# A change to a kernel

A Trainium2 kernel in raw Bass. Each change is traced through the code before it is run; then its result is given, and at the end why.

## The inputs

From the reference program:

~~~python
kernel_name = 'mk_prb_d1_jaxref_r8_c2dca7'
_drawn_inputs = setup_inputs
def setup_inputs(seed: int=0):
    np.random.seed(seed)
    _w = jnp.asarray
    def _L0_attn_setup():
        import math
        import jax, jax.numpy as jnp
        import numpy as np
        B, S, D, H = (1, 256, 256, 16)
        HD = D // H
        SCALE = HD ** (-0.5)
        EPS = 1e-05
        def _layernorm(y, w, b):
            mu = jnp.mean(y, -1, keepdims=True)
            var = jnp.mean((y - mu) ** 2, -1, keepdims=True)
            return (y - mu) * jax.lax.rsqrt(var + EPS) * w + b
        key = jax.random.key(seed)
        ks = jax.random.split(key, 8)
        std = D ** (-0.5)
        return {'x': jax.random.normal(ks[0], (B, S, D), jnp.float32), 'wq': jax.random.normal(ks[1], (D, D), jnp.float32) * std, 'wk': jax.random.normal(ks[2], (D, D), jnp.float32) * std, 'wv': jax.random.normal(ks[3], (D, D), jnp.float32) * std, 'wg': jax.random.normal(ks[4], (D, D), jnp.float32) * std, 'wo': jax.random.normal(ks[5], (D, D), jnp.float32) * std, 'ln_w': jnp.ones((D,), jnp.float32), 'ln_b': jnp.zeros((D,), jnp.float32)}
    _L0_attn_in = _L0_attn_setup()
    def _L0_ffn_setup():
        import jax, jax.numpy as jnp
        import numpy as np
        B, S, H = (1, 64, 256)
        I = 192
        E = 32
        K = 4
        SCALE = 1.8
        key = jax.random.key(seed)
        ks = jax.random.split(key, 9)
        init = lambda k, shape: jax.random.normal(k, shape, jnp.float32) * (1.0 / np.sqrt(shape[-1]))
        return {'x': jax.random.normal(ks[0], (B, S, H), jnp.float32), 'router_w': init(ks[1], (E, H)), 'router_b': jnp.zeros((E,), jnp.float32), 'gate_w': init(ks[2], (E, I, H)), 'up_w': init(ks[3], (E, I, H)), 'down_w': init(ks[4], (E, H, I)), 'shared_gate_w': init(ks[5], (I, H)), 'shared_up_w': init(ks[6], (I, H)), 'shared_down_w': init(ks[7], (H, I))}
    _L0_ffn_in = _L0_ffn_setup()
    _d = {'L0_attn_x': _L0_attn_in['x'], 'L0_attn_wq': _L0_attn_in['wq'], 'L0_attn_wk': _L0_attn_in['wk'], 'L0_attn_wv': _L0_attn_in['wv'], 'L0_attn_wg': _L0_attn_in['wg'], 'L0_attn_wo': _L0_attn_in['wo'], 'L0_attn_ln_w': _L0_attn_in['ln_w'], 'L0_attn_ln_b': _L0_attn_in['ln_b'], 'L0_ffn_router_w': _L0_ffn_in['router_w'], 'L0_ffn_router_b': _L0_ffn_in['router_b'], 'L0_ffn_gate_w': _L0_ffn_in['gate_w'], 'L0_ffn_up_w': _L0_ffn_in['up_w'], 'L0_ffn_down_w': _L0_ffn_in['down_w'], 'L0_ffn_shared_gate_w': _L0_ffn_in['shared_gate_w'], 'L0_ffn_shared_up_w': _L0_ffn_in['shared_up_w'], 'L0_ffn_shared_down_w': _L0_ffn_in['shared_down_w']}
    _x0 = _d['L0_attn_x']
    _d['L0_attn_x'] = jax.random.normal(jax.random.fold_in(jax.random.key(seed), 1), (2, 512, 256), dtype=_x0.dtype)
    del _x0
    return _d
def setup_inputs(seed=0):
    import zlib
    import numpy as np
    out = dict(_drawn_inputs(seed))
    spreads = {'L0_attn_ln_w': (1.0, 0.2), 'L0_attn_ln_b': (0.0, 0.1), 'L0_ffn_router_b': (0.0, 0.1)}
    factors = {}
    for name, (base, spread) in spreads.items():
        noise = np.random.default_rng([zlib.crc32(name.encode()), seed]).standard_normal(out[name].shape)
        drawn = base * np.exp(spread * noise) if base else spread * noise
        out[name] = jnp.asarray(drawn.astype(out[name].dtype))
    for name, factor in factors.items():
        out[name] = (out[name] * factor).astype(out[name].dtype)
    return out
~~~

## The kernel

This version passes the check below. Parts that the changes do not touch are left out, as marked.

~~~python
from contextlib import ExitStack
import numpy as np
import concourse.bass as bass
from concourse import mybir
F32 = mybir.dt.float32
BF16 = mybir.dt.bfloat16
U32 = mybir.dt.uint32
I32 = mybir.dt.int32
ALU = mybir.AluOpType
ACT = mybir.ActivationFunctionType
AX_X = mybir.AxisListType.X
P = 128
BATCH, SEQ, D = 2, 512, 256
TOK = BATCH * SEQ
NT = TOK // P
CPB = SEQ // P
KT = D // P
# ... lines 18 to 20 left out
EPS = 1e-5
E, TOPK, I = 32, 4, 192
I2 = I - P
RSCALE = 1.8
ROWS = TOK * TOPK
NA = NT * TOPK
# ... lines 27 to 39 left out
MAX_O = (TOPK * (TOK - P) // SUB) // SUBS
NB = E + MAX_O
O_BASE = (4, 7, 10, 13)
RING = 8
AHEAD = 4
YRING = 4
T_RANK, T_INVERT, T_EXPERT = 2, 6, 6
HOT_STEPS = {(3, "y"): 5, (4, "tok"): 5, (4, "z"): 6, (4, "y"): 6, (5, "tok"): 5, (5, "z"): 5}
HOT_PARTS = 2
DVE_PARTS = (((0, 0, D), (1, 0, D)), ((2, 0, D), (3, 0, D)), ((4, 0, D // 2), (4, D // 2, D)))
PE_TILES = (5, 6, 7)
# ... lines 51 to 62 stand in the diff
C_LT = C_TK + NA
C_EB = C_LT + P
C_ED = C_EB + E
C_END = C_ED + E
# ... lines 67 to 69 left out
def constants():
    gammas = (1.0 - np.exp(np.linspace(np.log(1 / 32), np.log(1 / 64), H)).astype(np.float32)).astype(np.float64)
    i = np.arange(P)
    c = np.zeros((P, C_END))
    c[:, C_ID:C_ID + P] = np.eye(P)
    c[:, C_BM:C_BM + P] = i[:, None] // HD == i[None, :] // HD
    for g in range(KT):
        row_gamma = gammas[HG * g + i // HD]
        c[:, C_QD + g * P:C_QD + (g + 1) * P] = SCALE * row_gamma[:, None] ** (i[None, :] + 1)
        c[:, C_GC + g] = row_gamma ** P
    c[:, C_KD:C_KD + H] = gammas[None, :] ** (P - 1 - i[:, None])
    for par in range(2):
        c[:, C_PM + par] = i // HD % 2 == par
    c[:, C_IO:C_IO + P] = i[None, :]
    c[:, C_PI] = i
    c[:, C_FILL] = ROWS + P + i
    for t in range(NT):
        for k in range(TOPK):
            c[:, C_TK + t * TOPK + k] = 1 + k * NT + t
# ... lines 89 to 118 left out
def build(nc, x, consts, decay, w_router, w_qkvg, w_out, lnwb, rbias, w_exp, w_ovf2, w_shared, xn_rows, xnt_rows, y_rows, out):
    with ExitStack() as ctx:
        def sb(name, shape, dt=F32):
            return ctx.enter_context(nc.sbuf_tensor(name, shape, dt))
        def sem(name):
            return ctx.enter_context(nc.semaphore(name))
        w_mem = sb("w_mem", [P, PAIRS * PW + SUBS * OW])
# ... lines 126 to 130 left out
        def early(*shape, dt=F32):
            n = int(np.prod(shape)) * mybir.dt.size(dt) // 4
            ap = arena[:, used[0]:used[0] + n]
            used[0] += n
            assert used[0] <= arena.shape[1]
            if dt != F32:
                ap = ap.bitcast(dt)
            if len(shape) == 2:
                ap = ap.rearrange("p (a b) -> p a b", a=shape[0])
            return ap
# ... lines 141 to 143 left out
        cst = sb("cst", [P, C_END])
# ... lines 145 to 154 left out
        topi = early(NT, 8, dt=U32)
        topf = early(NT, TOPK)
# ... lines 157 to 202 left out
        wo = early(KT, D)
        lnw = early(D)
# ... lines 205 to 215 stand in the diff
        yn = early(2, D)
        z1 = early(D)
# ... lines 218 to 228 left out
        mask_half = y_mem[:, 0:NT * E].bitcast(BF16).rearrange("p (t k e) -> p t k e", t=NT, k=TOPK // 2)
# ... lines 230 to 248 left out
        diag = w_early[:, NA * D:NA * D + len(PE_TILES) * TOPK * P].rearrange("p (a b) -> p a b", b=P)
        back = w_early[:, 0:NA * D].rearrange("p (t k d) -> p t k d", t=NT, k=TOPK)
# ... lines 251 to 254 left out
        ps_xt, ps_gu, ps_dn, ps_og, ps_ot = [ps_qk, ps_vg], [ps_s0, ps_s1], [ps_sg, ps_tr], ps_y, ps_po
        ps_sa, ps_sc, ps_sd = ps_xt, ps_gu, [ps_dn, [ps_og, ps_ot]]
# ... lines 257 to 262 stand in the diff
        wvg_in = sem("wvg_in")
        d_in = sem("d_in")
        dve_step = sem("dve_step")
        pool_seq = sem("pool_seq")
# ... lines 267 to 286 left out
        mo_sb = sem("mo_sb")
        nm_sb = sem("nm_sb")
        vg_ps = sem("vg_ps")
        vg_sb = sem("vg_sb")
# ... lines 291 to 305 left out
        yn_sb = sem("yn_sb")
        z_sb = sem("z_sb")
# ... lines 308 to 327 left out
        eid_sb = sem("eid_sb")
        codes_in = sem("codes_in")
        pool_go = sem("pool_go")
        tok_in = [sem(f"tok_in{i}") for i in range(RING)]
# ... lines 332 to 368 left out
        def states_before(t):
            return sum(1 for u in range(t) if u % CPB < CPB - 1)
        def state_reads(t):
            return sum(1 for u in range(t + 1) if u % CPB > 0)
# ... lines 373 to 377 left out
        def later_rounds(eng, body):
            eng.wait_ge(eid_sb, 1)
# ... lines 380 to 388 left out
        def _(sp):
            def tokens_in(u):
                s = slice(2 * u, 2 * u + 2)
                sp.dma_start(x_sb[:, s, :], x_v[:, s, :]).then_inc(x_in[u], 16)
            tokens_in(0)
            sp.dma_start(wqkvg[:, :, 0:2 * D], w_qkvg[:, :, 0:2 * D]).then_inc(wqk_in, 16)
            sp.dma_start(wqkvg[:, :, 2 * D:4 * D], w_qkvg[:, :, 2 * D:4 * D]).then_inc(wvg_in, 16)
# ... lines 396 to 401 stand in the diff
            for half in range(2):
                s = slice(half * NT // 2, (half + 1) * NT // 2)
                sp.wait_ge(xn_done, (half + 1) * NT // 2)
                sp.dma_start(xn_rows.rearrange("(t p) d -> p t d", p=P)[:, s, :], xn[:, s, :]).then_inc(xn_out, 16)
            sp.wait_ge(xnT_sb, NT // 2)
            sp.dma_start(xnt_rows, xnT[:, :, :].rearrange("p g n -> p (g n)")).then_inc(xnt_out, 16)
            def pairs_in(p, n):
                sp.dma_start(w_mem[:, p * PW:(p + n) * PW], w_exp[:, p * PW:(p + n) * PW]).then_inc(we_in[p + n - 1], 16)
            def overflow_in(first, signal):
                for j in range(SUBS):
                    e = sp.value_load(eid_row[0:1, bass.ds(first + j, 1)], min_val=0, max_val=E - 1)
                    sp.dma_start(o_mem[I2:P, j * OW + XW:(j + 1) * OW], w_ovf2[bass.ds(e * I2, I2), :]).then_inc(signal, 16)
            for p in range(0, EARLY, BATCH_IN):
                if p + BATCH_IN == EARLY:
                    sp.wait_ge(xnT_ps, NT // 2)
                    sp.wait_ge(xn_out, 32)
                pairs_in(p, BATCH_IN)
            sp.wait_ge(eid_sb, 1)
            sp.wait_ge(qk_ps, NT)
# ... lines 421 to 426 stand in the diff
                sp.wait_ge(we_in[p - 2 if p > EARLY else p - 1], 16)
                pairs_in(p, 1)
            sp.wait_ge(we_in[PAIRS - 1], 16)
            sp.wait_ge(res_sb, NT)
            for j in range(STATIC_O):
                need(sp, od_ps, j)
                overflow_in(SUBS * j, wo_in[j])
                if j == 0:
                    sp.dma_start(ws_mem[:, :], w_shared).then_inc(ws_in, 16)
            sp.wait_ge(xt_ps, len(X_ORDER))
            sp.dma_start(xg_mem[:, :], xnt_rows).then_inc(xnt_in, 16)
            def later(q):
                sp.wait_ge(l_idx, q + 1)
                overflow_in(SUBS * STATIC_O + SUBS * q, l_w)
            later_rounds(sp, later)
            for w in range(YRING):
                sp.wait_ge(sent[w], 16 * SENT[w])
            sp.wait_ge(l_end, 1)
            y_v = y_rows.rearrange("(k t p) d -> t p k d", t=NT, p=P)
            for t in range(NT):
                sp.dma_start(back[:, t], y_v[t]).then_inc(back_in[t], 16)
            for t in range(NT):
                if t in PE_TILES:
                    sp.wait_ge(sadd_sb, t + 1)
                else:
                    sp.wait_ge(tot_sb[t], sum(n == t for pair in DVE_PARTS for n, _, _ in pair))
                sp.dma_start(out_v[:, t, :], x_sb[:, t, :]).then_inc(out_done, 16)
# ... lines 454 to 460 stand in the diff
            act.dma_start(rb[:, :], rbias.partition_broadcast(P)).then_inc(r_in, 16)
            def take_features(u):
# ... lines 463 to 465 left out
            def take_queries_keys(t):
                act.wait_ge(qk_ps, t + 1)
                if t == 0:
                    act.wait_ge(c_in, 16)
                for par in range(2):
                    nc.scalar.activation(qeo[:, t % 2, par * KT * P:(par + 1) * KT * P], ps_qk[:, 0:KT * P], ACT.Copy,
                                         scale=cst[:, C_PM + par:C_PM + par + 1]).then_inc(q_ready, 1)
                nc.scalar.copy(qk[:, t % 2, :], ps_qk[:, :]).then_inc(qk_sb, 1)
# ... lines 474 to 485 left out
            def take_values_gate(t):
                act.wait_ge(vg_ps, t + 1)
                nc.scalar.copy(v[:, t % 2, :], ps_vg[:, 0:D]).then_inc(vg_sb, 1)
                if t >= 3:
                    act.wait_ge(z_sb, t - 2)
                nc.scalar.activation(gate[:, t % 3, :], ps_vg[:, D:2 * D], ACT.Silu).then_inc(vg_sb, 1)
            def take_transposed(t):
                act.wait_ge(trb_ps, t + 1)
                nc.scalar.copy(zT[:, :], ps_po[:, D:2 * D]).then_inc(trb_sb, 1)
            def take_outputs(t):
                act.wait_ge(y_ps, t + 1)
                nc.scalar.copy(yT[:, :], ps_y[:, 0:D]).then_inc(yt_sb, 1)
            def take_output_tokens(t):
                act.wait_ge(yt_ps, t + 1)
                nc.scalar.copy(ytok[:, t % 2, :], ps_y[:, D:2 * D]).then_inc(ytok_sb, 1)
            def normalise_output(t):
                act.wait_ge(nm_sb, t + 1)
                if t >= 2:
                    act.wait_ge(z_sb, t - 1)
                nc.scalar.activation(yn[:, t % 2, :], ytok[:, t % 2, :], ACT.Identity, scale=yrstd[:, t % 2:t % 2 + 1],
                                     bias=shift_y[:, t % 2:t % 2 + 1]).then_inc(yn_sb, 1)
            def take_pair_tokens(p):
                act.wait_ge(xt_ps, X_AT["P", 2 * p] + 1)
                need(act, gu_ps, 2 * (p - 1))
                nc.scalar.copy(xbT[:, p % 2, :], ps_xt[p % 2][:, :]).then_inc(xt_sb, 1)
# ... lines 511 to 513 left out
            def gate_unit(n):
                act.wait_ge(gu_ps, n + 1)
                gu, c = ps_gu[n % 2], slice(2 * P, 3 * P)
                nc.scalar.activation(silA[:, n % 2, :], gu[:, 0:P], ACT.Silu).then_inc(sil_sb, 1)
                nc.scalar.activation(silC[0:I2, n % 2, :], gu[I2:P, c], ACT.Silu).then_inc(sil_sb, 1)
# ... lines 519 to 529 left out
            def copies(s, half):
                for b, base in enumerate(O_BASE):
                    when = [(base - 1, 1), (base, 0), (base, 0), (base, 1)]
                    for j in range(SUBS):
                        if when[j] == (s, half):
                            if b == 0 and j == 0:
                                act.wait_ge(eid_sb, 1)
                                act.wait_ge(o_ps, NT)
                                for p in range(PAIRS):
                                    act.wait_ge(we_in[landed_with(p)], 16)
                            copy_static(b, j)
# ... lines 541 to 551 stand in the diff
                if s in O_BASE:
                    take_overflow_tokens(O_BASE.index(s))
                copies(s, 0)
                if s < PAIRS:
                    gate_unit(2 * s + 1)
                if s == 0:
                    normalise_output(NT - 1)
# ... lines 559 to 561 left out
                    gate_overflow(osil_sb)
# ... lines 563 to 598 stand in the diff
                    take_transposed(NT - 1)
# ... lines 600 to 614 left out
            def diagonals(i):
                for k in range(TOPK):
                    a = PE_TILES[i] * TOPK + k
                    nc.scalar.activation(diag[:, i * TOPK + k, :], ident, ACT.Copy, scale=rw[:, a:a + 1]).then_inc(diag_sb, 1)
# ... lines 619 to 624 left out
        def _(pool):
            steps = [0]
            def step(ins):
                steps[0] += 1
                ins.then_inc(pool_seq, 1)
                pool.wait_ge(pool_seq, steps[0])
            def decay_queries(t):
                pool.wait_ge(qk_sb, t + 1)
                nc.gpsimd.tensor_tensor(qd[:, t % 2, :], qk[:, t % 2, 0:KT * P], cst[:, C_QD:C_QD + KT * P], ALU.mult
                                        ).then_inc(qd_ready, 1)
# ... lines 635 to 644 stand in the diff
                if t == 0:
                    pool.wait_ge(w_in, 48)
                step(nc.gpsimd.tensor_tensor(z1[:, :], yn[:, t % 2, :], lnw[:, :], ALU.mult))
                step(nc.gpsimd.tensor_tensor(z1[:, :], z1[:, :], lnb[:, :], ALU.add))
                pool.wait_ge(vg_sb, 2 * (t + 1))
                nc.gpsimd.tensor_tensor(z[:, t % 2, :], z1[:, :], gate[:, t % 3, :], ALU.mult).then_inc(z_sb, 1)
            def column(b):
                return b[1] if b[0] == "P" else E + b[1]
            def gather(k):
                if k == 0:
                    pool.wait_ge(codes_in, 1)
                    pool.wait_ge(xn_out, 32)
                if k >= RING:
                    pool.wait_ge(xt_ps, x_done(k - RING))
                pool.sem_inc(pool_go, 1)
                c = column(SEQ_X[k])
                nc.gpsimd.indirect_dma_start(
                    xg[:, k % RING, :], None, xn_rows, bass.IndirectOffsetOnAxis(ap=codes[:, c, 0:1], axis=0),
                ).then_inc(tok_in[k % RING], 16)
# ... lines 664 to 671 left out
            def spread_values(t):
                pool.wait_ge(vg_sb, 2 * (t + 1))
# ... lines 674 to 681 left out
            step(nc.gpsimd.memset(minus_half[:, :], -0.5))
            def token_scale(i, s):
                pool.wait_ge(mom_sb, i + 1)
                nc.gpsimd.tensor_tensor(rstd[:, s], var_eps[:, s], minus_half[:, s], ALU.pow).then_inc(pow_sb, 1)
            token_scale(0, slice(0, 2))
# ... lines 687 to 693 stand in the diff
            for t in range(NT):
                if t == T_INVERT:
                    gather(0)
                    gather(1)
# ... lines 698 to 703 stand in the diff
                    output_scale(t - 1)
                if t == T_INVERT:
                    gather(2)
# ... lines 707 to 719 stand in the diff
                if k + RING + AHEAD < len(SEQ_X):
                    gather(k + RING + AHEAD)
# ... lines 722 to 736 left out
        def _(dve):
            steps = [0]
            def step(ins):
                steps[0] += 1
                ins.then_inc(dve_step, 1)
                dve.wait_ge(dve_step, steps[0])
            def refine(i, s):
                y, a, h = rstd[:, s], newton[:, s], half_v[:, s]
                dve.wait_ge(pow_sb, i + 1)
                step(nc.vector.tensor_tensor(a, y, y, ALU.mult))
                step(nc.vector.tensor_tensor(a, a, h, ALU.mult))
                step(nc.vector.scalar_tensor_tensor(y, a, 1.5, y, ALU.add, ALU.mult))
# ... lines 749 to 754 left out
            def normalise(t):
                nc.vector.tensor_scalar(xn[:, t, :], x_sb[:, t, :], mv[:, t, 0:1], rstd[:, t:t + 1],
                                        ALU.subtract, ALU.mult).then_inc(xn_done, 1)
            def scale_moments(s):
                nc.vector.tensor_scalar(var_eps[:, s], mv[:, s, 1], EPS, None, ALU.add)
                nc.vector.tensor_scalar(half_v[:, s], mv[:, s, 1], EPS, -0.5, ALU.add, ALU.mult).then_inc(mom_sb, 1)
# ... lines 761 to 778 left out
            def take_logits():
                dve.wait_ge(lg_ps, 1)
                dve.wait_ge(r_in, 32)
                for h in range(2):
                    ins = nc.vector.tensor_tensor(
                        logits[:, :, :].rearrange("p (j h) e -> p j h e", h=2)[:, :, h],
                        ps_vg[:, (2 + h) * P:(3 + h) * P].rearrange("p (j e) -> p j e", e=E),
                        rb[:, :].unsqueeze(1).broadcast_to([P, NT // 2, E]), ALU.add)
                ins.then_inc(lg_sb, 1)
            def choose_experts():
# ... lines 789 to 792 left out
                for t in range(NT):
                    last = nc.vector.max_index(topi[:, t, :], top[:, t, :], logits[:, t, :])
# ... lines 795 to 802 stand in the diff
            def mark_choices():
                by_k = chosen[:, :, :].rearrange("p (t k) e -> p t k e", k=TOPK)
                step(nc.vector.tensor_tensor(mask_half[:, :, :, :], by_k[:, :, 0:2], by_k[:, :, 2:4], ALU.add))
                nc.vector.tensor_tensor(mask[:, :, :], mask_half[:, :, 0], mask_half[:, :, 1], ALU.add).then_inc(mask_sb, 1)
            def weigh_choices():
# ... lines 808 to 810 left out
                nc.vector.scalar_tensor_tensor(rw[:, :].rearrange("p (t k) -> p t k", k=TOPK), ex[:, :, :], RSCALE,
                                               exs[:, :].unsqueeze(2).broadcast_to([P, NT, TOPK]), ALU.mult, ALU.mult)
            def take_ranks():
                dve.wait_ge(rank_ps, 1)
                r = ps_qk[:, D:2 * D].rearrange("p (t e) -> p t e", t=NT)
                nc.vector.tensor_tensor(ranks[:, :, :], r, cst[:, C_EB:C_EB + E].unsqueeze(1).broadcast_to([P, NT, E]),
                                        ALU.add)
# ... lines 818 to 824 stand in the diff
                step(nc.vector.tensor_copy(nsub[:, :], over_i[:, :]))
                dve.wait_ge(pool_cst, 1)
                step(nc.vector.tensor_tensor_scan(ends[:, :], ones_e[:, :], nsub[:, :], 0.0, ALU.mult, ALU.add))
# ... lines 828 to 836 stand in the diff
                    ranks[:, :, :].unsqueeze(2).broadcast_to([P, NT, TOPK, E]), ALU.mult))
# ... lines 838 to 845 left out
            def one_hot_positions(part):
                a = slice(part * NA // HOT_PARTS, (part + 1) * NA // HOT_PARTS)
                dve.wait_ge(abs_sb, a.stop)
                nc.vector.tensor_scalar(pos_hot[:, a, :], pos_hot[:, a, :], 0.0, None, ALU.is_equal).then_inc(pos_hot_sb, 1)
            def one_hot_blocks():
                step(nc.vector.tensor_tensor(blk_hot[:, :, :], cst[:, C_IO:C_IO + NB].unsqueeze(1).broadcast_to([P, NA, NB]),
                                             blk_f[:, :].unsqueeze(2).broadcast_to([P, NA, NB]), ALU.is_equal))
            def code_blocks():
                step(nc.vector.tensor_tensor(blk_code[:, :, 0:NB], blk_hot[:, :, :],
                                             cst[:, C_TK:C_TK + NA].unsqueeze(2).broadcast_to([P, NA, NB]), ALU.mult))
            def code_rows():
                nc.vector.tensor_scalar(blk_code[:, :, NB:2 * NB], blk_hot[:, :, :], cst[:, C_PI:C_PI + 1], None,
                                        ALU.mult).then_inc(hot_sb, 1)
            def take_inverse():
                dve.wait_ge(inv_ps, 1)
                nc.vector.tensor_copy(inv[:, :], ps_qk[:, 0:2 * NB]).then_inc(inv_sb, 1)
            def make_codes():
                dve.wait_ge(inv_sb, 1)
                nc.vector.tensor_scalar(unused[:, :], inv[:, 0:NB], 0.0, cst[:, C_FILL:C_FILL + 1],
                                        ALU.is_equal, ALU.mult)
                step(nc.vector.tensor_scalar(code_f[:, :], inv[:, 0:NB], float(P), float(-P), ALU.mult, ALU.add))
                step(nc.vector.tensor_tensor(code_f[:, :], code_f[:, :], unused[:, :], ALU.add))
                step(nc.vector.tensor_tensor(codes[:, 0:NB, 1], code_f[:, :], inv[:, NB:2 * NB], ALU.add))
                nc.vector.tensor_scalar(codes[:, 0:NB, 0], codes[:, 0:NB, 1], TOK - 1, None,
                                        ALU.bitwise_and).then_inc(codes_in, 1)
            def find_block_experts():
                step(nc.vector.tensor_scalar(rounds_i[0:1, :], ends[0:1, E - 1:E], float(STATIC_O * SUBS - SUBS + 1),
                                             float(-(STATIC_O * SUBS - SUBS + 1)), ALU.max, ALU.add))
                nc.vector.tensor_scalar(eid_row[:, P:P + 1], rounds_i[0:1, :], SUBS.bit_length() - 1, None,
                                        ALU.logical_shift_right)
                step(nc.vector.tensor_scalar(le[:, :], ends[:, :], cst[:, C_PI:C_PI + 1], None, ALU.is_le))
                step(nc.vector.reduce_sum(eid[:, :], le[:, :], AX_X))
                nc.vector.tensor_scalar(eid[:, :], eid[:, :], float(E - 1), None, ALU.min).then_inc(eid_in, 1)
            def take_block_experts():
                dve.wait_ge(eid_ps, 1)
                nc.vector.tensor_copy(eid_row[:, 0:P], ps_qk[0:1, 0:P]).then_inc(eid_sb, 1)
            def decay_scores(t, r):
# ... lines 883 to 888 stand in the diff
                dve.wait_ge(kt_ps, states_before(t) + 1)
                nc.vector.tensor_tensor(ktok[:, :].rearrange("p (h d) -> p h d", h=H),
                                        ps_po[:, 0:D].rearrange("p (h d) -> p h d", h=H),
                                        cst[:, C_KD:C_KD + H].unsqueeze(2).broadcast_to([P, H, HD]),
                                        ALU.mult).then_inc(kt_sb, 1)
            def update_state(t):
                dve.wait_ge(pr_ps, states_before(t) + 1)
                first = t % CPB == 0
                to = state if first else pmask
                ins = nc.vector.tensor_tensor(to[:, :].rearrange("p (g n) -> p g n", g=KT),
                                              ps_po[:, 0:KT * P].rearrange("p (g n) -> p g n", g=KT),
                                              cst[:, C_BM:C_BM + P].unsqueeze(1).broadcast_to([P, KT, P]), ALU.mult)
                if first:
                    ins.then_inc(st_sb, 1)
                    return
                step(ins)
                for g in range(KT):
                    s = slice(g * P, (g + 1) * P)
                    last = nc.vector.scalar_tensor_tensor(state[:, s], state[:, s], cst[:, C_GC + g:C_GC + g + 1],
                                                          pmask[:, s], ALU.mult, ALU.add)
                last.then_inc(st_sb, 1)
# ... lines 910 to 921 stand in the diff
                need(dve, dn_ps, 2 * (p - 1))
                nc.vector.tensor_tensor(hA[:, n % 4, :], silA[:, n % 2, :], gu[:, P:2 * P], ALU.mult).then_inc(h_sb, 1)
                half = slice(0, I2) if n % 2 == 0 else slice(I2, P)
                nc.vector.tensor_tensor(hC[half, p % 2, :], silC[0:I2, n % 2, :], gu[0:I2, c], ALU.mult).then_inc(h_sb, 1)
# ... lines 926 to 929 left out
            def multiply_overflow(signal):
                nc.vector.tensor_tensor(hO[:, 0:P], silO[:, 0:P], ps_og[:, P:2 * P], ALU.mult).then_inc(signal, 1)
                nc.vector.tensor_tensor(hO[:, P:I], silO[:, P:I], ps_og[:, 2 * P:2 * P + I2], ALU.mult).then_inc(signal, 1)
# ... lines 933 to 939 left out
            def expert_step(s, middle=None):
# ... lines 941 to 951 left out
                if s >= 1:
# ... lines 953 to 965 stand in the diff
                if t == T_RANK - 1:
                    choose_experts()
# ... lines 968 to 1004 stand in the diff
                for w in range(YRING):
# ... lines 1006 to 1016 left out
            def shared_hidden(i):
                dve.wait_ge(ssil_sb, 2 * (i + 1))
                need(dve, sdn_ps, 2 * (i - 1))
                nc.vector.tensor_tensor(hSA[:, i % 2, :], silSA, ps_sa[i % 2][:, 2 * P:4 * P], ALU.mult).then_inc(sh_sb, 1)
                for j in range(2):
                    half, c = slice(j * I2, (j + 1) * I2), slice(j * P, (j + 1) * P)
                    nc.vector.tensor_tensor(hSC[half, i % 2, :], silSC[0:I2, c], ps_sc[i % 2][0:I2, c], ALU.mult
                                            ).then_inc(sh_sb, 1)
            def add_sums(n):
                dve.wait_ge(sdn_ps, n + 1)
                nc.vector.tensor_tensor(x_sb[:, n, :], x_sb[:, n, :], ps_sd[n // 2 % 2][n % 2][:, 0:D], ALU.add).then_inc(sadd_sb, 1)
            def add_routed(pair):
                done = {}
                for k in range(TOPK):
                    for n, lo, hi in pair:
# ... lines 1032 to 1036 left out
                        a = n * TOPK + k
# ... lines 1038 to 1060 left out
        def _(pe):
# ... lines 1062 to 1067 left out
            pe.wait_ge(c_in, 16)
# ... lines 1069 to 1077 left out
            def router_logits():
                pe.wait_ge(r_in, 32)
                pe.wait_ge(xnT_sb, NT // 2)
                pe.wait_ge(vg_sb, 4)
# ... lines 1082 to 1092 left out
            def route_ranks():
                pe.wait_ge(qk_sb, T_RANK + 2)
# ... lines 1095 to 1107 left out
            def route_inverse():
                pe.wait_ge(qk_sb, T_INVERT + 1)
                pe.wait_ge(hot_sb, 1)
                pe.wait_ge(pos_hot_sb, HOT_PARTS)
# ... lines 1112 to 1129 left out
            def project_vg(t):
                if t >= 1:
                    pe.wait_ge(vg_sb, 2 * t)
# ... lines 1133 to 1166 left out
            def chunk_products(t):
                pe.wait_ge(kt_sb, states_before(t) + 1)
                pe.wait_ge(vg_sb, 2 * (t + 1))
# ... lines 1170 to 1195 left out
            def transpose_outputs(t):
                pe.wait_ge(yt_sb, t + 1)
                for g in range(KT):
                    last = nc.tensor.transpose(ps_y[:, D + g * P:D + (g + 1) * P], yT[:, g * P:(g + 1) * P], ident)
                last.then_inc(yt_ps, 1)
            def transpose_back(t):
                pe.wait_ge(z_sb, t + 1)
                pe.wait_ge(st_sb, states_before(min(t + 2, NT)))
                need(pe, res_sb, t)
                for g in range(KT):
                    last = nc.tensor.transpose(ps_po[:, D + g * P:D + (g + 1) * P], z[:, t % 2, g * P:(g + 1) * P], ident)
                last.then_inc(trb_ps, 1)
            def project_out(t):
                pe.wait_ge(trb_sb, t + 1)
                if t == 0:
                    pe.wait_ge(w_in, 48)
                o = ps_po[:, D:2 * D]
                for g in range(KT):
                    last = nc.tensor.matmul(o, zT[:, g * P:(g + 1) * P], wo[:, g, :], start=(g == 0), stop=(g == KT - 1))
                last.then_inc(o_ps, 1)
            def transpose_pair(p):
                for j in range(2):
                    k = AT["P", 2 * p + j]
                    pe.wait_ge(tok_in[k % RING], 16 * (k // RING + 1))
                if p >= 2:
                    pe.wait_ge(xt_sb, X_AT["P", 2 * (p - 2)] + 1)
                for j in range(2):
                    k = AT["P", 2 * p + j]
                    for g in range(KT):
                        last = nc.tensor.transpose(ps_xt[p % 2][:, (2 * g + j) * P:(2 * g + j + 1) * P],
                                                   xg[:, k % RING, g * P:(g + 1) * P], ident)
                last.then_inc(xt_ps, 1)
# ... lines 1228 to 1296 left out
                pe.wait_ge(oht_sb, j + 1)
                overflow_down().then_inc(od_ps, 1)
# ... lines 1299 to 1311 stand in the diff
                    k = AT["O", O_BASE.index(s)]
                    pe.wait_ge(tok_in[k % RING], 16 * (k // RING + 1))
                    pe.wait_ge(res_sb, NT)
                    transpose_overflow(xg[:, k % RING, :]).then_inc(xt_ps, 1)
# ... lines 1316 to 1322 stand in the diff
                    gate_up_overflow(O_BASE.index(s - 1))
                if s >= 1:
# ... lines 1325 to 1335 left out
            for t in range(NT):
                more = t + 1 < NT
                scores(t)
                if t == T_INVERT:
                    route_inverse()
# ... lines 1341 to 1346 stand in the diff
                    transpose_outputs(t - 1)
                if t == 1:
                    transpose_logits()
                if 1 <= t < NT - 1:
                    project_qk(t + 1)
# ... lines 1352 to 1370 stand in the diff
                    router_logits()
                if t % CPB < CPB - 1:
# ... lines 1373 to 1378 stand in the diff
                pe.wait_ge(l_tok, 16 * (q + 1))
                transpose_overflow(ysb[:, 1, :]).then_inc(l_xt, 1)
# ... lines 1381 to 1419 left out
            def weigh_routed(i):
                n = PE_TILES[i]
                pe.wait_ge(back_in[n], 16)
                pe.wait_ge(diag_sb, TOPK * (i + 1))
# ... lines 1424 to 1434 left out
def expert_weights(a):
    gate, up, down = (a["ffn_" + n + "_w"] for n in ("gate", "up", "down"))
# ... lines 1437 to 1450 left out
def shared_weights(a):
    gate, up, down = (a["ffn_shared_" + n + "_w"] for n in ("gate", "up", "down"))
# ... lines 1453 to 1458 left out
def kernel(**inp):
# ... lines 1460 to 1464 left out
    consts, decay = constants()
# ... lines 1466 to 1488 left out
~~~

## The check

Each version is built for the chip and then run in the instruction-level simulator with its race detector on. The run must end, and the outputs must be finite and agree with the reference within bounds. A version can fail by a data race, a semaphore race, a deadlock, NaN or inf, wrong values, a read of memory that it has not written, or a refusal by the build. The simulator fills memory that was never written with NaN and refuses most reads of bytes that still belong to an earlier tile. The race detector takes semaphore waits and drains, with what follows from them, as order. Queue order serves between TensorE's matmuls and transposes, except in the row-tile case below; on another engine it does not order a compute instruction's write after an earlier compute instruction's read, whatever the distance. It also counts as data races, when nothing orders them, two engines on one PSUM bank and 32-partition quadrant, reads included; two matmuls from different row tiles of one tiling mode into one bank and quadrant; and two Pool instructions in which different Q7 cores both read or both write the same 16 partitions, the cores being counted from each operand's start partition. A wait on an engine's compute instruction covers its earlier compute instructions. Most reads of SBUF or PSUM bytes last written under another tensor's name are refused, padding included.

## Change 1, to the kernel above

~~~diff
--- before.py
+++ after.py
@@ -51,12 +51,12 @@
 WARM_UP = 20
 CT = 32
 C_ID = 0
-C_BM = C_ID + P
+C_PM = C_ID + P
+C_BM = C_PM + 2
 C_QD = C_BM + P
 C_KD = C_QD + KT * P
 C_GC = C_KD + H
-C_PM = C_GC + KT
-C_IO = C_PM + 2
+C_IO = C_GC + KT
 C_PI = C_IO + P
 C_FILL = C_PI + 1
 C_TK = C_FILL + 1
@@ -205,11 +205,11 @@
         lnb = early(D)
         gate = early(3, D)
         ystats = early(6)
-        yhalf = early(1)
+        yhalf = early(2)
         ynewton = early(1)
-        yvar = early(1)
+        yvar = early(2)
         minus_half = early(NT)
-        ymv = early(2)
+        ymv = early(2, 2)
         yrstd = early(2)
         shift_y = early(2)
         ytok = early(2, D)
@@ -257,6 +257,7 @@
         ident = cst[:, C_ID:C_ID + P]
         x_in = [sem(f"x_in{i}") for i in range(NT // 2)]
         c_in = sem("c_in")
+        c2_in = sem("c2_in")
         r_in = sem("r_in")
         w_in = sem("w_in")
         wqk_in = sem("wqk_in")
@@ -396,6 +397,7 @@
             for u in range(1, NT // 2):
                 tokens_in(u)
             sp.dma_start(dec[:, :], decay).then_inc(d_in, 16)
+            sp.dma_start(cst[:, C_BM:C_END], consts[:, C_BM:C_END]).then_inc(c2_in, 16)
             sp.dma_start(wo[:, :, :], w_out).then_inc(w_in, 16)
             sp.dma_start(lnw[:, :], lnwb[0].partition_broadcast(P)).then_inc(w_in, 16)
             sp.dma_start(lnb[:, :], lnwb[1].partition_broadcast(P)).then_inc(w_in, 16)
@@ -421,6 +423,7 @@
             sp.wait_ge(vg_ps, NT)
             sp.wait_ge(kt_ps, states_before(NT))
             sp.wait_ge(xnt_out, 16)
+            sp.wait_ge(tok_in[3], 16)
             for p in range(EARLY, PAIRS):
                 if p == EARLY + 3:
                     sp.wait_ge(y_ps, NT)
@@ -454,7 +457,7 @@
             sp.wait_ge(out_done, 16 * NT)
         @block.scalar
         def _(act):
-            act.dma_start(cst[:, :], consts).then_inc(c_in, 16)
+            act.dma_start(cst[:, 0:C_BM], consts[:, 0:C_BM]).then_inc(c_in, 16)
             act.wait_ge(ones_sb, 1)
             nc.scalar.activation(zT[:, 0:1], ones_bf[:, 0:1], ACT.Silu)
             act.dma_start(wr[:, :, :], w_router).then_inc(r_in, 16)
@@ -541,11 +544,10 @@
             def expert_step(s):
                 if 0 < s < PAIRS - 1:
                     take_pair_tokens(s + 1)
+                if s == 1:
+                    take_transposed(NT - 2)
                 if 0 < s < PAIRS:
                     gate_unit(2 * s)
-                if s == 0:
-                    take_output_tokens(NT - 1)
-                    take_transposed(NT - 2)
                 if s - 2 in O_BASE:
                     act.wait_ge(oht_ps, O_BASE.index(s - 2) + 1)
                     take_overflow_hidden().then_inc(oht_sb, 1)
@@ -563,36 +565,37 @@
             take_features(0)
             take_queries_keys(0)
             take_values_gate(0)
-            for t in range(NT):
+            for t in range(NT - 1):
                 if t >= 1:
                     take_output_tokens(t - 1)
                 hot_positions(t, "tok")
-                if t + 1 < NT:
-                    take_queries_keys(t + 1)
-                else:
-                    take_pair_tokens(0)
+                take_queries_keys(t + 1)
                 if t == 0:
                     take_features(1)
                     take_features(2)
                 if t >= 2:
                     take_transposed(t - 2)
                 hot_positions(t, "z")
-                if t + 1 < NT:
-                    take_values_gate(t + 1)
+                take_values_gate(t + 1)
                 if t == 0:
                     take_features(3)
+                take_outputs(t)
                 if t >= 1:
                     normalise_output(t - 1)
-                if t + 1 == NT:
-                    gate_unit(0)
-                take_outputs(t)
                 hot_positions(t, "y")
                 if t == 0:
                     take_logits_transposed()
                 if t == 1:
                     act.wait_ge(soft_in, 1)
                     nc.scalar.activation(ex[:, :, :], ex[:, :, :], ACT.Exp).then_inc(soft_ex, 1)
+            take_pair_tokens(0)
+            take_output_tokens(NT - 2)
+            gate_unit(0)
+            take_outputs(NT - 1)
             take_pair_tokens(1)
+            take_output_tokens(NT - 1)
+            take_transposed(NT - 3)
+            normalise_output(NT - 2)
             for s in range(PAIRS + 1):
                 expert_step(s)
                 if s == 1:
@@ -635,10 +638,10 @@
             def output_scale(t):
                 s = slice(t % 2, t % 2 + 1)
                 pool.wait_ge(mo_sb, t + 1)
-                step(nc.gpsimd.tensor_tensor(yrstd[:, s], yvar[:, :], minus_half[:, 0:1], ALU.pow))
-                step(nc.gpsimd.tensor_scalar(ynewton[:, :], yrstd[:, s], yrstd[:, s], yhalf[:, :], ALU.mult, ALU.mult))
+                step(nc.gpsimd.tensor_tensor(yrstd[:, s], yvar[:, s], minus_half[:, 0:1], ALU.pow))
+                step(nc.gpsimd.tensor_scalar(ynewton[:, :], yrstd[:, s], yrstd[:, s], yhalf[:, s], ALU.mult, ALU.mult))
                 step(nc.gpsimd.tensor_scalar(yrstd[:, s], ynewton[:, :], 1.5, yrstd[:, s], ALU.add, ALU.mult))
-                nc.gpsimd.tensor_scalar(shift_y[:, s], yrstd[:, s], ymv[:, 0:1], -1.0, ALU.mult, ALU.mult
+                nc.gpsimd.tensor_scalar(shift_y[:, s], yrstd[:, s], ymv[:, t % 2, 0:1], -1.0, ALU.mult, ALU.mult
                                         ).then_inc(nm_sb, 1)
             def gate_output(t):
                 pool.wait_ge(yn_sb, t + 1)
@@ -687,7 +690,7 @@
             nc.gpsimd.memset(ones_e[:, :], 1.0)
             step(nc.gpsimd.memset(vz[:, :, :], 0.0))
             token_scale(1, slice(2, NT))
-            pool.wait_ge(c_in, 16)
+            pool.wait_ge(c2_in, 16)
             nc.gpsimd.tensor_copy(iota_bf[:, :], cst[:, C_IO:C_IO + P])
             nc.gpsimd.tensor_copy(lt_bf[:, :], cst[:, C_LT:C_LT + P]).then_inc(pool_cst, 1)
             spread_values(0)
@@ -698,6 +701,7 @@
                 if t == T_INVERT + 1:
                     gather(4)
                     gather(5)
+                    gather(6)
                 if (t + 1) % CPB > 0:
                     decay_queries(t + 1)
                 if t >= 1:
@@ -707,13 +711,10 @@
                     gather(3)
                 if t + 1 < NT:
                     spread_values(t + 1)
-                if t >= 1:
+                if 1 <= t < NT - 2:
                     gate_output(t - 1)
-                if t == T_INVERT + 1:
-                    gather(6)
-                    gather(7)
+            gather(7)
             output_scale(NT - 1)
-            gate_output(NT - 1)
             for k in range(RING, RING + AHEAD):
                 gather(k)
             for k in range(len(SEQ_X)):
@@ -795,8 +796,9 @@
                 step(last)
                 nc.vector.tensor_tensor(ex[:, :, :], top[:, :, 0:TOPK], top[:, :, 0:1].broadcast_to([P, NT, TOPK]),
                                         ALU.subtract).then_inc(soft_in, 1)
+            def choices_as_numbers():
+                step(nc.vector.tensor_copy(topf[:, :, :], topi[:, :, 0:TOPK]))
             def spread_choices():
-                step(nc.vector.tensor_copy(topf[:, :, :], topi[:, :, 0:TOPK]))
                 step(nc.vector.tensor_tensor(
                     chosen[:, :, :], cst[:, C_IO:C_IO + E].unsqueeze(1).broadcast_to([P, NA, E]),
                     topf[:, :, :].rearrange("p t k -> p (t k)").unsqueeze(2).broadcast_to([P, NA, E]), ALU.is_equal))
@@ -818,7 +820,7 @@
                 nc.vector.tensor_scalar(spill[:, :, :], r, float(P), None, ALU.is_ge)
                 nc.vector.tensor_scalar(over_i[:, :], ps_qk[:, 0:E], float(P), float(SUB - 1 - P), ALU.max, ALU.add
                                         ).then_inc(rank_sb, 1)
-            def rank_slots():
+            def count_blocks():
                 dve.wait_ge(rank_sb, 1)
                 step(nc.vector.tensor_scalar(over_i[:, :], over_i[:, :], SUB.bit_length() - 1, None,
                                              ALU.logical_shift_right))
@@ -828,9 +830,11 @@
                 step(nc.vector.tensor_tensor(base[:, :], ends[:, :], nsub[:, :], ALU.subtract))
                 step(nc.vector.scalar_tensor_tensor(shift[:, :], base[:, :], float(SUB), cst[:, C_ED:C_ED + E],
                                                     ALU.mult, ALU.add))
+            def shift_ranks():
                 step(nc.vector.tensor_tensor(spill[:, :, :], spill[:, :, :],
                                              shift[:, :].unsqueeze(1).broadcast_to([P, NT, E]), ALU.mult))
                 step(nc.vector.tensor_tensor(ranks[:, :, :], ranks[:, :, :], spill[:, :, :], ALU.add))
+            def choose_slots():
                 step(nc.vector.tensor_tensor(
                     prod[:, :, :].rearrange("p (t k) e -> p t k e", k=TOPK),
                     chosen[:, :, :].rearrange("p (t k) e -> p t k e", k=TOPK),
@@ -883,6 +887,7 @@
                 dve.wait_ge(sc_ps, 4 * t + r + 1)
                 if t == 0 and r == 0:
                     dve.wait_ge(d_in, 16)
+                    dve.wait_ge(c2_in, 16)
                 nc.vector.tensor_tensor(st[:, 4 * r * P:4 * (r + 1) * P], ps_s[r][:, :],
                                         dec[:, 4 * r * P:4 * (r + 1) * P], ALU.mult).then_inc(sc_sb, 1)
             def decay_keys(t):
@@ -910,12 +915,20 @@
             def add_residual(t):
                 dve.wait_ge(o_ps, t + 1)
                 nc.vector.tensor_tensor(x_sb[:, t, :], x_sb[:, t, :], ps_po[:, D:2 * D], ALU.add).then_inc(res_sb, 1)
+            def gate_output(t):
+                dve.wait_ge(yn_sb, t + 1)
+                if t == NT - 3:
+                    dve.wait_ge(z_sb, t)
+                step(nc.vector.tensor_tensor(z1[:, :], yn[:, t % 2, :], lnw[:, :], ALU.mult))
+                step(nc.vector.tensor_tensor(z1[:, :], z1[:, :], lnb[:, :], ALU.add))
+                dve.wait_ge(vg_sb, 2 * (t + 1))
+                nc.vector.tensor_tensor(z[:, t % 2, :], z1[:, :], gate[:, t % 3, :], ALU.mult).then_inc(z_sb, 1)
             def output_moments(t):
                 dve.wait_ge(ytok_sb, t + 1)
                 step(nc.vector.bn_stats(ystats[:, :], ytok[:, t % 2, :]))
-                step(nc.vector.bn_aggr(ymv[:, :], ystats[:, :]))
-                nc.vector.tensor_scalar(yvar[:, :], ymv[:, 1:2], EPS, None, ALU.add)
-                nc.vector.tensor_scalar(yhalf[:, :], ymv[:, 1:2], EPS, -0.5, ALU.add, ALU.mult).then_inc(mo_sb, 1)
+                step(nc.vector.bn_aggr(ymv[:, t % 2, :], ystats[:, :]))
+                nc.vector.tensor_scalar(yvar[:, t % 2:t % 2 + 1], ymv[:, t % 2, 1:2], EPS, None, ALU.add)
+                nc.vector.tensor_scalar(yhalf[:, t % 2:t % 2 + 1], ymv[:, t % 2, 1:2], EPS, -0.5, ALU.add, ALU.mult).then_inc(mo_sb, 1)
             def multiply_unit(n):
                 dve.wait_ge(sil_sb, 2 * (n + 1))
                 gu, p, c = ps_gu[n % 2], n // 2, slice(2 * P, 3 * P)
@@ -953,13 +966,15 @@
                     results(s - 1)
             for t in range(NT):
                 for r in range(HG // 2):
+                    if t == NT - 1 and r == 2:
+                        update_state(t - 1)
+                    if t == T_INVERT and r == 3:
+                        take_inverse()
+                        make_codes()
                     decay_scores(t, r)
                 if t == T_RANK - 1:
                     take_logits()
-                if t == T_INVERT:
-                    take_inverse()
-                    make_codes()
-                if t % CPB > 0:
+                if t % CPB > 0 and t < NT - 1:
                     update_state(t - 1)
                 if t == 0:
                     decay_keys(t)
@@ -968,37 +983,47 @@
                 if t == T_RANK:
                     mark_choices()
                 if t == T_RANK + 1:
+                    choose_slots()
                     assign_slots()
+                if t == T_RANK + 2:
                     dve.wait_ge(pos_sb, 1)
                     one_hot_blocks()
-                if t == T_RANK + 2:
                     code_blocks()
-                    code_rows()
                 if t >= 1:
                     output_moments(t - 1)
                 if t == T_RANK - 1:
-                    spread_choices()
+                    choices_as_numbers()
                 if t == T_RANK:
+                    take_ranks()
+                    count_blocks()
+                if t == T_RANK + 3:
+                    code_rows()
                     weigh_choices()
-                    take_ranks()
-                    rank_slots()
-                if t == T_RANK + 3:
-                    for part in range(HOT_PARTS):
-                        one_hot_positions(part)
+                    one_hot_positions(0)
                 if t == T_EXPERT:
                     find_block_experts()
-                if t >= 2:
+                if 2 <= t < NT - 1:
                     add_residual(t - 2)
+                if t == T_RANK:
+                    shift_ranks()
                 if 0 < t % CPB < CPB - 1 or t == CPB:
                     decay_keys(t)
+                if t == T_RANK - 1:
+                    spread_choices()
+                if t == T_RANK + 3:
+                    one_hot_positions(1)
                 if t == T_EXPERT:
                     take_block_experts()
+            gate_output(NT - 3)
             def finish_attention(s):
                 if s == 0:
                     output_moments(NT - 1)
-                    add_residual(NT - 2)
-                if s == 2:
-                    add_residual(NT - 1)
+                    gate_output(NT - 2)
+                    add_residual(NT - 3)
+                if s == 1:
+                    gate_output(NT - 1)
+                if s in (1, 2):
+                    add_residual(NT - 3 + s)
             for s in range(PAIRS + 1):
                 expert_step(s, lambda: finish_attention(s))
             def later(q):
@@ -1299,13 +1324,12 @@
             def expert_step(s):
                 if 0 < s < PAIRS - 1:
                     transpose_pair(s + 1)
+                if s == 1:
+                    transpose_back(NT - 2)
                 if 0 < s < PAIRS:
                     gate_up(2 * s)
-                if s == 0:
-                    transpose_outputs(NT - 1)
-                    transpose_back(NT - 2)
-                if s == 2:
-                    project_out(NT - 1)
+                if s in (1, 2):
+                    project_out(NT - 3 + s)
                 if s - 2 in O_BASE:
                     transpose_hidden(O_BASE.index(s - 2))
                 if s in O_BASE:
@@ -1316,7 +1340,7 @@
                 if s < PAIRS:
                     gate_up(2 * s + 1)
                 if s == 0:
-                    project_out(NT - 2)
+                    project_out(NT - 3)
                 if s - 2 in O_BASE:
                     down_overflow(O_BASE.index(s - 2))
                 if s - 1 in O_BASE:
@@ -1341,6 +1365,9 @@
                 if t == 0:
                     transpose_tokens(1)
                     transpose_tokens(2)
+                if not more:
+                    pe.wait_ge(eid_sb, 1)
+                    transpose_pair(0)
                 if t % CPB > 0:
                     chunk_products(t - 1)
                 if t >= 1:
@@ -1352,19 +1379,17 @@
                 if more:
                     project_vg(t + 1)
                 else:
-                    pe.wait_ge(eid_sb, 1)
-                    transpose_pair(0)
                     gate_up(0)
                 if t == T_RANK:
                     route_ranks()
                 if t == T_EXPERT:
                     route_experts()
-                if t >= 2:
+                if t >= 2 and more:
                     transpose_back(t - 2)
                 from_state(t)
                 if t == 0:
                     transpose_tokens(3)
-                if t >= 2:
+                if t >= 2 and more:
                     project_out(t - 2)
                 weigh_values(t)
                 if t == 0:
@@ -1373,6 +1398,8 @@
                     transpose_keys(t)
             pe.wait_ge(vg_sb, 2 * NT)
             transpose_pair(1)
+            transpose_outputs(NT - 1)
+            transpose_back(NT - 3)
             for s in range(PAIRS + 1):
                 expert_step(s)
             def later(q):
~~~

### Trace

1. Hunks in order.
 - Column map: `C_PM` moves to directly after `C_ID`, and `C_BM` now starts the second part.
 - Arena: `yhalf` 1→2, `yvar` 1→2, `ymv` 2→(2,2).
 - New semaphore `c2_in`. SP loads `cst[:, C_BM:C_END]`, ACT loads `cst[:, 0:C_BM]`.
 - SP gains `sp.wait_ge(tok_in[3], 16)` before the late pair loads.
 - ACT loop stops at NT-2. Its tail is written out, and `take_transposed(NT - 2)` moves to s==1.
 - Pool: indexed moment slots, `c2_in` wait, `gather(6)` and `gather(7)` moved, `gate_output` kept only for 0..4.
 - DVE: routing functions split and moved, a new `gate_output` for 5..7, `update_state(6)` inside the r loop of t=7, `take_inverse` before r=3 of t=6.
 - PE: `transpose_pair(0)` earlier, `transpose_back`/`project_out` of 5 and 6 later, `transpose_outputs(7)` before the expert loop.

2. Constants. NT=8, CPB=4. The first part is 128+2 columns, `ident` and `C_PM`. ACT reads `C_PM` after `c_in`, and PE reads `ident` after `pe.wait_ge(c_in, 16)`. Pool waits `c2_in` before its first copy of `C_IO`, hence before `decay_queries` reads `C_QD`. DVE waits `c2_in` at `t == 0 and r == 0`, before `C_BM`, `C_KD`, `C_IO` and `C_EB`. The DMA destinations are disjoint. Each printed reader is covered.

3. New moment slots. Does DVE overwrite `ymv[t%2]` while Pool reads it for t-2? `output_moments(t)` waits `ytok_sb >= t+1`. ACT's `take_output_tokens(t)` comes after `normalise_output(t-2)`, which waited `nm_sb >= t-1`, the last Pool reader. For t=3, normalise(1) is in ACT trip 2 and tokens(3) in trip 4. For t=7, normalise(5) is in trip 6 and tokens(7) in the tail. The same chain frees `yrstd` and `shift_y`. Shapes stay [P,1] for scalars and two columns for `bn_aggr`. The arena grows 4 words; its `assert` depends on a size that is left out.

4. Who increments `z_sb`? Pool trips t=1..5 give gate_output(0..4), values 1..5. DVE gives 5, 6, 7, values 6..8. DVE's first waits `dve.wait_ge(z_sb, t)` with t=5, so the two engines' increments are ordered, and Pool's last use of `z1` and its `w_in` wait (for `lnw`, `lnb`) are inherited.

5. Does DVE write `z1` before its own last read of it? The write-after-read needs a wait, not queue order.
 - 5→6: `output_moments(NT - 1)` stands between, with `step(...)` waiting on a later DVE instruction; that covers it.
 - 6→7: the yn_sb>=8 wait does not cover it, since normalise(7) only asks z_sb>=6. Another path: PE `transpose_back(6)` waits z_sb>=7 at s==1 and precedes `gate_up(2)`; then `gate_unit(2)` gives sil_sb 6, awaited by `multiply_unit(2)`. Whether that call stands before `middle` in DVE's `expert_step` is in left-out lines. The printed lines offer the ordering but do not show its place.

6. `z` and `gate` slots. gate_output(7) writes z[1], read by transpose_back(5). Its yn_sb 8 comes from ACT after `take_transposed(NT - 3)`, which waited trb_ps 6. gate_output(6) writes z[0], read by transpose_back(4), covered by take_transposed(4) in ACT trip 6. `take_values_gate(7)` overwrites gate[1] after z_sb>=5, that is gate_output(4). `yn[0]` for normalise(6) asks z_sb>=5. These slots are safe.

7. Is there a cycle at t=7? PE runs scores(7), then eid_sb, set by DVE at the end of t=6. `transpose_pair(0)` needs early gathers, issued in Pool t=6. Then chunk_products(6) needs kt_sb 6 from DVE t=6. DVE does r=0,1, then `update_state(6)` waits pr_ps 6, which chunk_products now supplies before gate_up(0). ACT tail: pair tokens 0, output tokens 6, gate_unit(0), outputs 7. Each is produced by PE in the same order. No cycle.

8. Tail. PE: pair 1, transpose_outputs(7) (yt_sb 8), transpose_back(5) (z_sb 6). DVE gate_output(5) needs yn_sb 6, from ACT trip 6, whose nm_sb 6 is Pool trip 6. PE s=0: gate_up(1), project_out(5), needing trb_sb 6 from the ACT tail. DVE s=0: moments 7 (ytok_sb 8), gate 6 (yn_sb 7), residual 5 (o_ps 6). Pool output_scale(7) needs mo_sb 8. ACT normalise(7) needs nm_sb 8 and z_sb 6. PE s=1: transpose_back(6) needs z_sb 7 and res_sb 6, then project_out(6) needs trb_sb 7. ACT s=1 does `take_transposed(NT - 2)` before gate_unit(2). All are met in turn.

9. PSUM. `transpose_pair(0)` fills ps_qk. ACT's reads ended at qk_sb 8, which `decay_queries`-side consumers also use; PE's own wait for it inside scores(7) is left out. DVE's inverse and expert reads both precede eid_sb, now waited directly before it. For ps_po, chunk_products(6) follows eid_sb, hence add_residual(4). transpose_back(5) waits all 6 states and `need(pe, res_sb, t)`; transpose_back(6) has residual 5 ahead of it. So ps_po is not touched by two engines without order between them in these stretches.

10. Routing moves. mask at t=2 uses `chosen` from the end of t=1. Ranks, block counts and shift stay in t=2 in the old order. choose_slots at t=3 follows shift_ranks' `step`. blk_hot at t=4 and code_rows at t=5 precede route_inverse's hot_sb wait at t=6. pos_hot part 1 needs 32 of abs_sb; the steps 5+5+6+6+5+5 sum to 32, the last at ACT (5,"z"), before any need of inv_ps. weigh_choices at t=5 precedes eid_sb on DVE, so late weight loads cannot overtake it.

11. SP. `tok_in[3] >= 16`: could gather(11) meet it? That gather waits xt_ps for k=3, itself after PE saw 16, so it is the same value. gather(3) waits on nothing SP does later. gather(6) and gather(7) no longer follow gate_output(6). Whether xg slots share bytes with earlier data is left out.

12. Weighing. No printed line gives a certain fault. The riskiest access is DVE's `z1` write in gate_output(7). The line that can close it is multiply_unit's `dve.wait_ge(sil_sb, 2 * (n + 1))`, fed through transpose_back(6). Next come arena space and the earlier gathers. A pass is forecast, with a data race as the chief alternative.

Verdict before the run: it passes the check (chance of passing: 70 in 100).

### Result

The version passed the check.

## Why change 1 passed

A near version failed with a data race:

~~~text
RaceCondition: Single-core race (core 0)
WRITE(w_mem) without proper synchronization with prior op READ(w_mem) which is Pool instruction #85, but this WRITE is only synchronized with Pool instructions through #78.
Prior Instruction I-1477 :  PL TensorScalarPtr wait:S[pool_seq]>=33 out=[dt.float32@w_mem_set+38677:[[41984, 128], [1, 1]]] in=[dt.float32@w_mem_set+38675:[[41984, 128], [1, 1]], dt.float32@w_mem_set+38673:[[41984, 128], [1, 1]], -1] op0=AluOpType.mult reverse0=False op1=AluOpType.mult reverse1=False apply_transpose=False is_tensor_scalar_addr=False is_scalar_tensor_tensor=False is_tensor_tensor_scan=False negate_second_output=False  update:S[nm_sb]++1
[cut]
~~~

From that version to this one:

~~~diff
--- before.py
+++ after.py
@@ -206,9 +206,9 @@
         gate = early(3, D)
         ystats = early(6)
-        yhalf = early(1)
+        yhalf = early(2)
         ynewton = early(1)
-        yvar = early(1)
+        yvar = early(2)
         minus_half = early(NT)
-        ymv = early(2)
+        ymv = early(2, 2)
         yrstd = early(2)
         shift_y = early(2)
@@ -639,8 +639,8 @@
                 s = slice(t % 2, t % 2 + 1)
                 pool.wait_ge(mo_sb, t + 1)
-                step(nc.gpsimd.tensor_tensor(yrstd[:, s], yvar[:, :], minus_half[:, 0:1], ALU.pow))
-                step(nc.gpsimd.tensor_scalar(ynewton[:, :], yrstd[:, s], yrstd[:, s], yhalf[:, :], ALU.mult, ALU.mult))
+                step(nc.gpsimd.tensor_tensor(yrstd[:, s], yvar[:, s], minus_half[:, 0:1], ALU.pow))
+                step(nc.gpsimd.tensor_scalar(ynewton[:, :], yrstd[:, s], yrstd[:, s], yhalf[:, s], ALU.mult, ALU.mult))
                 step(nc.gpsimd.tensor_scalar(yrstd[:, s], ynewton[:, :], 1.5, yrstd[:, s], ALU.add, ALU.mult))
-                nc.gpsimd.tensor_scalar(shift_y[:, s], yrstd[:, s], ymv[:, 0:1], -1.0, ALU.mult, ALU.mult
+                nc.gpsimd.tensor_scalar(shift_y[:, s], yrstd[:, s], ymv[:, t % 2, 0:1], -1.0, ALU.mult, ALU.mult
                                         ).then_inc(nm_sb, 1)
             def gate_output(t):
@@ -927,7 +927,7 @@
                 dve.wait_ge(ytok_sb, t + 1)
                 step(nc.vector.bn_stats(ystats[:, :], ytok[:, t % 2, :]))
-                step(nc.vector.bn_aggr(ymv[:, :], ystats[:, :]))
-                nc.vector.tensor_scalar(yvar[:, :], ymv[:, 1:2], EPS, None, ALU.add)
-                nc.vector.tensor_scalar(yhalf[:, :], ymv[:, 1:2], EPS, -0.5, ALU.add, ALU.mult).then_inc(mo_sb, 1)
+                step(nc.vector.bn_aggr(ymv[:, t % 2, :], ystats[:, :]))
+                nc.vector.tensor_scalar(yvar[:, t % 2:t % 2 + 1], ymv[:, t % 2, 1:2], EPS, None, ALU.add)
+                nc.vector.tensor_scalar(yhalf[:, t % 2:t % 2 + 1], ymv[:, t % 2, 1:2], EPS, -0.5, ALU.add, ALU.mult).then_inc(mo_sb, 1)
             def multiply_unit(n):
                 dve.wait_ge(sil_sb, 2 * (n + 1))
~~~

The place to look at is the reuse of `ymv`, `yvar` and `yhalf`. DVE's `output_moments(t)` writes them, and Pool's `output_scale(t)` reads them.

In the passing kernel ACT ran `normalise_output(6)`, which waits `nm_sb` 7, before `take_output_tokens(7)`. So `ytok_sb` 8, DVE's wait in `output_moments(7)`, implied that Pool had finished reading tile 6. The change swaps the two in the ACT tail: `take_output_tokens(NT - 1)` now precedes `normalise_output(NT - 2)`.

With one slot, as in the near version, nothing orders DVE's write for tile 7 after Pool's read for tile 6. The message names that reader: a multiply into +38677 with inputs +38675 and +38673, updating `nm_sb`. That is the `shift_y` line, reading `ymv`. Its `pool_seq>=33` fits t = 6: 7·3 steps of `output_scale`, 5·2 of `gate_output` and the two printed memset steps. The message as shown does not name the writer. `bn_aggr` is the only printed write of `ymv`, tile 7's is the next one after this read, and the repair changes only the slots of these three buffers.

Here `ymv[:, t % 2, :]` sends tile 7 to slot 1, last read for tile 5. ACT's `normalise_output(5)` in trip 6 waited `nm_sb` 6 before the tail's `take_output_tokens(7)`, so that reuse is ordered. The rule comes from the check's description: between two engines only semaphore waits and drains, with what follows from them, count as order.

On a chip. No chip run of this version is shown, and a pass in the simulator leaves that open.

The trace in hindsight. The forecast was right. Step 3 decided it: it tested the slot against t-2 and gave the right pair, `normalise_output(5)` in trip 6 before tile 7's tokens in the tail. It did not say that one slot would fail for tile 6, and step 12 named `z1` as the riskiest access instead; the near version broke at the moments.

Step 5 rested on the unseen place of `middle` inside `expert_step`; the pass shows that the checker found `z1` ordered there. Step 3's doubt about the arena `assert` is settled too: four more words fit. Step 7's supply of gathers for `transpose_pair(0)` rested on a left-out sequence, and the run ended, so that supply suffices.

To carry over. When a change moves one engine's copy ahead of the step that waited for another engine's reader, check each single buffer that this order protected, and give it a second slot whose older reader is still waited for.
